# A change to a kernel

A Trainium2 kernel in raw Bass. Each change is traced through the code before it is run; then its result is given, and at the end why.

## The inputs

From the reference program:

~~~python
kernel_name = 'mk_adaln_d1_jaxref_r4_ee35c0'
~~~

The reference program's inputs, by name, type and shape:

~~~text
L0_attn_x: float32 [2, 2048, 256]
L0_attn_Wq: float32 [256, 1024]
L0_attn_Wk: float32 [256, 1024]
L0_attn_Wv: float32 [256, 1024]
L0_attn_Wo: float32 [1024, 256]
L0_ffn_g1: float32 [256]
L0_ffn_g2: float32 [256]
L0_ffn_Wq: float32 [256, 256]
L0_ffn_Wkc: float32 [64, 256]
L0_ffn_Wvc: float32 [64, 256]
L0_ffn_Wo: float32 [256, 256]
L0_ffn_Wr: float32 [8, 256]
L0_ffn_expert_bias: float32 [8]
L0_ffn_sW1: float32 [256, 256]
L0_ffn_sW2: float32 [256, 256]
L0_ffn_sW3: float32 [256, 256]
L0_ffn_eW1: float32 [8, 256, 256]
L0_ffn_eW2: float32 [8, 256, 256]
L0_ffn_eW3: float32 [8, 256, 256]
L0_c: float32 [2, 256]
L0_wmod: float32 [256, 1536]
~~~

## The kernel

This version passes the check below. Parts that the changes do not touch are left out, as marked.

~~~python
from contextlib import ExitStack
import concourse.bass as bass
from concourse import mybir
ALU = mybir.AluOpType
ACT = mybir.ActivationFunctionType
AX = mybir.AxisListType
F32 = mybir.dt.float32
F32R = mybir.dt.float32r
BF16 = mybir.dt.bfloat16
P = 128
D = 256
KD = D // P
NB = 2
SEQ = 2048
TOK = NB * SEQ
CH = 512
CT = CH // P
NC = SEQ // CH
NG = NB * NC
NT = SEQ // P
EPS_LN = 1e-5
EPS_RMS = 1e-6
H1 = 16
DH = 64
WIN = 64
HP = H1 // 2
KW = WIN + P
# ... lines 28 to 31 left out
NE = 8
FF = 256
KF = FF // P
# ... lines 35 to 53 left out
def modulation_rows(nc, sems, block_name, ctx, A, rows, row, plus_one, on_vector):
    sb = lambda n, s, d: ctx.enter_context(nc.sbuf_tensor(block_name + n, s, d))
# ... lines 56 to 89 left out
    def vector(dve):
# ... lines 91 to 95 left out
        for j in range(on_vector):
            for b in range(NB):
                dve.wait_ge(s_mm, n + 1)
                add = 1.0 if plus_one[j] else 0.0
# ... lines 100 to 102 left out
def floor_gate(nc, dve, gate, size, s_g, on=None):
    v = on or nc.vector
    v.tensor_scalar(size, gate, -1.0, 0.25, ALU.mult, ALU.max).then_inc(s_g, 1)
    dve.wait_ge(s_g, 1)
    v.tensor_tensor(size, size, gate, ALU.max).then_inc(s_g, 1)
    dve.wait_ge(s_g, 2)
    v.tensor_scalar(gate, gate, 0.0, 2.0, ALU.is_ge, ALU.mult).then_inc(s_g, 1)
    dve.wait_ge(s_g, 3)
    v.tensor_scalar(gate, gate, -1.0, None, ALU.add).then_inc(s_g, 1)
    dve.wait_ge(s_g, 4)
    v.tensor_tensor(gate, gate, size, ALU.mult).then_inc(s_g, 1)
def newton_rsqrt(nc, dve, root, var, scratch, wait, done):
    nc.vector.tensor_tensor(scratch, root, root, ALU.mult).then_inc(done, 1)
    wait(1)
    nc.vector.scalar_tensor_tensor(out=scratch, in0=var, scalar=-0.5, in1=scratch, op0=ALU.mult, op1=ALU.mult).then_inc(done, 1)
    wait(2)
    nc.vector.scalar_tensor_tensor(out=root, in0=scratch, scalar=1.5, in1=root, op0=ALU.add, op1=ALU.mult).then_inc(done, 1)
    wait(3)
def windowed_attention(nc, sems, A, x1, mv2):
    with ExitStack() as ctx:
        sb = lambda n, s, d: ctx.enter_context(nc.sbuf_tensor("wa_" + n, s, d))
        bank = lambda n: ctx.enter_context(nc.psum_tensor("wa_" + n, [P, 512], F32))
# ... lines 125 to 131 stand in the diff
            raw = c2.enter_context(nc.sbuf_tensor("wa_raw", [P, KD * 3 * H1 * DH], F32))
            raw_o = c2.enter_context(nc.sbuf_tensor("wa_raw_o", [P, HP * D], F32))
            gate_abs = c2.enter_context(nc.sbuf_tensor("wa_gate_abs", [P, NB, D], F32))
            sem = lambda n: sems.take("wa0_" + n)
            s_hi, s_lo, s_id, s_m, s_g, s_g2, s_rows = (sem(n) for n in ("hi", "lo", "id", "m", "g", "g2", "rows"))
            s_w = [sem(f"w{i}") for i in range(5)]
            late = c2.enter_context(nc.sbuf_tensor("wa_late", [P, 3, NB, D], F32))
# ... lines 139 to 147 left out
            def _(sp):
                load(sp)
                for i in range(4):
                    sp.dma_start(raw[:, i * 1536:(i + 1) * 1536],
                                 A["wqkv"].rearrange("p k n -> p (k n)")[:, i * 1536:(i + 1) * 1536]).then_inc(s_w[i], 16)
                sp.dma_start(raw_o[:], A["wo"].rearrange("p h n -> p (h n)")).then_inc(s_w[4], 16)
                sp.wait_ge(s_g2, 5)
                sp.dma_start(A["rows"], late[:]).then_inc(s_rows, 16)
                sp.wait_ge(s_rows, 16)
            @block.scalar
            def _(act):
                mscalar(act)
                for i, (src, (hi, lo)) in enumerate(parts):
                    act.wait_ge(s_w[i], 16)
                    nc.scalar.copy(hi, src).then_inc(s_hi, 1)
# ... lines 163 to 165 left out
            def _(dve):
# ... lines 167 to 170 left out
                for i, (src, (hi, lo)) in enumerate(parts):
                    dve.wait_ge(s_hi, i + 1)
                    nc.vector.tensor_tensor(lo, src, hi.bitcast(F32), ALU.subtract).then_inc(s_lo, 1)
# ... lines 174 to 177 left out
                mtensor(pe)
            @block.gpsimd
            def _(pool):
                nc.gpsimd.memset(ident[:], 0.0).then_inc(s_id, 1)
                nc.gpsimd.memset(mask[:], 0.0).then_inc(s_m, 1)
                pool.wait_ge(s_id, 1)
                nc.gpsimd.affine_select(out=ident[:], in_=ident[:], compare_op=ALU.not_equal, fill=1.0, base=0,
# ... lines 185 to 194 stand in the diff
        xa = sb("xa", [P, CT, D], F32)
        xr = sb("xr", [P, CT, D], F32)
        stats = sb("stats", [P, CT, 6], F32)
# ... lines 198 to 208 stand in the diff
        qq = [sb(f"qq{i}", [P, 2, CH], F32R) for i in range(2)]
        RING = 2 * CT
# ... lines 211 to 230 stand in the diff
        begin_counts(nc, [S[n] for n in PER])
        INIT = 5
        block = ctx.enter_context(nc.Block())
# ... lines 234 to 242 stand in the diff
            def need(name, n, apart=False):
                if isinstance(g, int) and g * PER[name] + n <= 0:
                    return
                eng.wait_ge(S[name], START + g * PER[name] + n)
                if apart or eng is nc.sync:
                    eng.sem_inc(S["carrier"], 1)
            return need
# ... lines 250 to 263 stand in the diff
        BLOCKS = [(0, WIN, 0)] + [(WIN + KW * t, KW if t < CT - 1 else P, P * t) for t in range(CT)]
        @block.sync
        def _(sp):
            def load_x(nxt, m):
                nxt("hT", 0)
                sp.dma_start(xa[:], A["x"][:, bass.ds(m * CT, CT), :]).then_inc(S["x"], 16)
            def load_residual(need, g):
                need("out", 0)
                need("bn2", 0)
                sp.dma_start(xr[:], A["x"][:, bass.ds(g * CT, CT), :]).then_inc(S["xr"], 16)
            def value_halo(need, part):
                need("pv", 8 * part - 8)
                need("vhalo", 16 * part)
                sp.dma_start(v_st[WIN:P, 0, 8 * part:8 * part + 8, :].bitcast(F32),
                             v_st[WIN:P, CT, 8 * part:8 * part + 8, :].bitcast(F32)).then_inc(S["vhalo"], 16)
            def store(need, g):
                need("res2", 0)
                sp.dma_start(x1[:, bass.ds((g - 1) * CT, CT), :], xr[:]).then_inc(S["out"], 16)
            load_x(counts(sp, 0), 0)
            sp.wait_ge(S["init"], INIT)
# ... lines 284 to 295 left out
            store(counts(sp, NG - 1), NG - 1)
            load_residual(counts(sp, NG - 1), NG - 1)
            store(counts(sp, NG), NG)
            sp.wait_ge(S["out"], START + 16 * NG)
        @block.gpsimd
        def _(pool):
            nc.gpsimd.memset(v_st[:, CT, :, :].bitcast(F32), 0.0).then_inc(S["init"], 1)
            nc.gpsimd.memset(v_st[0:WIN, 0, :, :].bitcast(F32), 0.0).then_inc(S["init"], 1)
            nc.gpsimd.memset(k_halo[:].bitcast(F32), 0.0).then_inc(S["init"], 1)
# ... lines 305 to 321 stand in the diff
                nc.gpsimd.tensor_copy(kk[i % 2][:, :, 0:WIN], k_halo[:, i % HP, :, :]).then_inc(S["krest"], 1)
            def halo_out(need, i):
                need("klo", i + 1)
                need("krest", i + 1, apart=True)
                nc.gpsimd.tensor_copy(k_halo[:, i % HP, :, :], kk[i % 2][:, :, CH:CH + WIN]).then_inc(S["ksave"], 1)
# ... lines 327 to 346 stand in the diff
        def _(act):
            def q_hi(need, i):
                need("pq", i + 1)
                need("s", 2 * (i - 1))
                nc.scalar.copy(qq[i % 2][:, 0, :], x_bank("qlo", i)[:]).then_inc(S["qhi"], 1)
            def k_hi(need, i):
                need("pk", i + 1)
                need("s", 2 * (i - 1))
                need("ksave", i - 1)
                nc.scalar.copy(kk[i % 2][:, 0, WIN:], x_bank("klo", i)[:]).then_inc(S["khi"], 1)
            def v_hi(need, n):
# ... lines 358 to 361 left out
                nc.scalar.copy(v_st[:, t + 1, 8 * part:8 * part + 8, 0:DH],
                               x_bank("vlo", n)[:].rearrange("p (h n) -> p h n", h=8)).then_inc(S["vhi"], 1)
            def exp(need, i, t):
                n = CT * i + t
                need("ttr", n + 1)
                for hd in range(2):
                    p = prob[:, n % RING, hd, WIN:]
                    x = nc.scalar.activation(p, p, ACT.Exp, bias=nmax[:, n % RING, hd:hd + 1], scale=-1.0,
                                             accum_out=rsum[:, n % RING, hd:hd + 1])
                x.then_inc(S["exp"], 1)
            def t_hi(need, i, t):
                need("t", CT * i + t + 1)
                need("pv", 2 * (i - 1))
                nc.scalar.copy(pT[i % 2][0][:, :, KW * t:KW * t + KW],
                               b_t[:, 0:2 * KW].rearrange("p (h n) -> p h n", h=2)).then_inc(S["thi"], 1)
# ... lines 377 to 401 stand in the diff
                    o_half(need, w - 3, 0)
                if live(w - 1):
                    exp(need, w - 1, 0)
                if live(w):
                    q_hi(need, w)
                if live(w - 2):
# ... lines 408 to 424 stand in the diff
                    o_half(need, w - 3, 1)
                if live(w - 1):
                    exp(need, w - 1, 3)
                if live(w):
                    for n in VALUES[w][1:]:
# ... lines 430 to 436 stand in the diff
        def _(dve):
            def lo(out, source, hi, sem):
                nc.vector.tensor_tensor(out, source, hi.bitcast(F32), ALU.subtract).then_inc(S[sem], 1)
            def q_lo(need, i):
                need("qhi", i + 1)
                lo(qq[i % 2][:, 1, :], x_bank("qlo", i)[:], qq[i % 2][:, 0, :], "qlo")
            def k_lo(need, i):
                need("khi", i + 1)
                lo(kk[i % 2][:, 1, WIN:], x_bank("klo", i)[:], kk[i % 2][:, 0, WIN:], "klo")
            def v_lo(need, n):
                part, t = n // CT, n % CT
                need("vhi", n + 1)
                lo(v_st[:, t + 1, 8 * part:8 * part + 8, DH:P], x_bank("vlo", n)[:].rearrange("p (h n) -> p h n", h=8),
                   v_st[:, t + 1, 8 * part:8 * part + 8, 0:DH], "vlo")
            def ttr(need, i, t):
                n = CT * i + t
                need("s", 2 * i + t // 2 + 1)
                need("t", n - RING + 1, apart=True)
                m = mask0[:] if t == 0 else mask[:, 1, :]
                for hd in range(2):
                    x = nc.vector.tensor_tensor_reduce(prob[:, n % RING, hd, WIN:], b_s[hd][:, SW * (t % 2):SW * (t % 2) + KW], m,
# ... lines 458 to 467 stand in the diff
                   pT[i % 2][0][:, :, KW * t:KW * t + KW], "tlo")
# ... lines 469 to 478 stand in the diff
                    nc.vector.bn_stats(stats[:, t, :], xa[:, t, :]).then_inc(S["bn"], 1)
            def variances(need):
                for t in range(CT):
                    need("bn", t + 1, apart=True)
                    nc.vector.bn_aggr(mv[:, t, :], stats[:, t, :]).then_inc(S["ag"], 1)
# ... lines 484 to 512 stand in the diff
            def residual_variances(need, g):
                need("mvc", -1)
                for t in range(CT):
                    need("bn2", t + 1 - CT, apart=True)
                    nc.vector.bn_aggr(mv_now[:, t, :], stats2[:, t, :]).then_inc(S["ag2"], 1)
            def keep_variances(need, g):
                need("ag2", 0)
                nc.vector.tensor_copy(mv2[:, bass.ds((g - 1) * CT, CT), :], mv_now[:]).then_inc(S["mvc"], 1)
            def begin(need, g):
# ... lines 522 to 567 stand in the diff
                if w == 6 and live(-1):
# ... lines 569 to 639 stand in the diff
            def scores(need, i, group):
                if group == 0:
                    need("qlo", i + 1)
                    need("klo", i + 1)
                    need("krest", i + 1)
                need("ttr", CT * i + 2 * group)
                for t in (2 * group, 2 * group + 1):
                    for m, (a, e) in enumerate(SPLIT3):
                        for hd in range(2):
                            rows = slice(DH * hd, DH * hd + DH)
# ... lines 650 to 661 left out
            def pv(need, i, hd):
                need("tlo", CT * (i + 1))
                need("oa", 2 * i + hd)
                if i % 4 == 0 and hd == 0:
                    need("vlo", CT * (i // 4 + 1))
                    need("vhalo", 16 * (i // 4 + 1))
                for j, (at, n, to) in enumerate(BLOCKS):
                    for w, wide in ((0, P), (1, DH)):
                        x = nc.tensor.matmul(b_o[0:wide, to:to + n], v_st[:, j, 2 * (i % HP) + hd, 0:wide],
                                             pT[i % 2][w][:, hd, at:at + n], start=(j == 0 and w == 0),
                                             stop=(j == CT and w == 1), skip_group_check=True)
# ... lines 673 to 681 stand in the diff
                                             stop=(i % HP == HP - 1 and n == 2), skip_group_check=True)
                x.then_inc(S["wo"], 1)
# ... lines 684 to 722 stand in the diff
def split_weights(nc, sems, name, sources):
    s_w, s_hi, s_lo = (sems.take(f"{name}_{n}") for n in ("raw", "hi", "lo"))
    loads = sum(len(src[0]) for src in sources)
    def load(sp):
        for drams, raw, hi, lo in sources:
            for dram, at in drams:
                sp.dma_start(at, dram).then_inc(s_w, 16)
    def scalar(act):
        act.wait_ge(s_w, 16 * loads)
        for drams, raw, hi, lo in sources:
            nc.scalar.copy(hi, raw).then_inc(s_hi, 1)
    def vector(dve):
        for i, (drams, raw, hi, lo) in enumerate(sources):
            dve.wait_ge(s_hi, i + 1)
            nc.vector.tensor_tensor(lo, raw, hi.bitcast(F32), ALU.subtract).then_inc(s_lo, 1)
    return load, scalar, vector
def make_ident(nc, pool, ident, s_id):
    nc.gpsimd.memset(ident[:], 0.0).then_inc(s_id, 1)
    pool.wait_ge(s_id, 1)
    nc.gpsimd.affine_select(out=ident[:], in_=ident[:], compare_op=ALU.not_equal, fill=1.0, base=0,
                            pattern=[[-1, P]], channel_multiplier=1).then_inc(s_id, 1)
def latent_attention(nc, sems, A, x1, x2, sum_squares, mv):
    with ExitStack() as ctx:
        sb = lambda n, s, d: ctx.enter_context(nc.sbuf_tensor("la_" + n, s, d))
        wq = [sb(f"wq{s}", [P, KD, H2, P], F32R) for s in ("hi", "lo")]
        wk = [sb(f"wk{s}", [P, KD, P], F32R) for s in ("hi", "lo")]
        wv = [sb(f"wv{s}", [P, KD, D], F32R) for s in ("hi", "lo")]
        wo = [sb(f"wo{s}", [P, H2, D], F32R) for s in ("hi", "lo")]
# ... lines 751 to 754 left out
        rstd, var, newton = (sb(n, [P, TOK // P], F32) for n in ("rstd", "var", "newton"))
        ms, rrms, newton2 = (sb(n, [P, CT], F32) for n in ("ms", "rrms", "newton2"))
        square = sb("square", [P, D], F32)
        xa = sb("xa", [P, CT, D], F32)
        nxT = [sb(f"nxT{s}", [P, KD, CH], F32R) for s in ("hi", "lo")]
        q_st = sb("q_st", [P, H2, SEQ], F32R)
        kk = [sb(f"k{s}", [P, SEQ], F32R) for s in ("hi", "lo")]
        v_st = sb("v_st", [P, KT, P], F32R)
        q_now = sb("q_now", [P, H2, P], F32R)
        prob = sb("prob", [P, H2, SEQ], F32)
# ... lines 765 to 767 left out
        rsum = sb("rsum", [P, H2, 2], F32)
# ... lines 769 to 771 left out
        rinv = sb("rinv", [P, H2], F32)
        pT = [sb(f"pT{s}", [P, KT, 2, P], F32R) for s in ("hi", "lo")]
        oT = [sb(f"oT{s}", [P, H2, P], F32R) for s in ("hi", "lo")]
        b_s = ctx.enter_context(nc.psum_tensor("la_b_s", [P, 4, 512], F32))
        b_t = [ctx.enter_context(nc.psum_tensor(f"la_b_t{i}", [P, 512], F32)) for i in range(2)]
        b_o = ctx.enter_context(nc.psum_tensor("la_b_o", [P, 512], F32))
        b_y = ctx.enter_context(nc.psum_tensor("la_b_y", [P, 512], F32))
        PREP = dict(nx=CT, nT=KD, nhi=KD, nlo=KD, qp=H2, qhi=H2, qlo=H2, kp=1, khi=1, klo=1, vp=2, vhi=2, vlo=2)
        TILE = dict(qn=H2, s=2 * H2, mxp=2 * H2, nm=H2, exp=2 * H2, lev=H2, pt=H2, rt=H2, rc=H2, pn=2 * H2, t=4 * H2, thi=4 * H2,
                    tlo=4 * H2, pv=8, ohi=2, olo=2, y=1, res=1, sqr=1)
        S = {n: sems.take("la_" + n) for n in [*PREP, *TILE, "carrier"]}
# ... lines 783 to 830 left out
                    def need(name, n, apart=False):
                        g = b * NC + c
                        if name in PREP:
                            eng.wait_ge(S[name], START + g * PREP[name] + max(n, 0))
                        else:
                            eng.wait_ge(S[name], START + b * (NT * TILE[name]))
                        if apart or eng is nc.sync:
                            eng.sem_inc(S["carrier"], 1)
# ... lines 839 to 851 left out
        def _(pool):
# ... lines 853 to 864 left out
            def normalise(need, m, h):
                need("lev", m + 1, apart=True)
                nc.gpsimd.tensor_tensor(part[:, h, :], rsum[:, h, :], level[:, h, :], ALU.mult).then_inc(S["pt"], 1)
                need("pt", m + 1, apart=True)
                nc.gpsimd.tensor_tensor(rtot[:, h:h + 1], part[:, h, 0:1], part[:, h, 1:2], ALU.add).then_inc(S["rt"], 1)
                need("rc", m + 1, apart=True)
                for j in range(2):
                    p = prob[:, h, HALF * j:HALF * j + HALF]
                    nc.gpsimd.tensor_scalar(p, p, rinv[:, h:h + 1], level[:, h, j:j + 1], ALU.mult, ALU.mult).then_inc(S["pn"], 1)
            phases(pool, nothing, tile, lambda need, b: normalise(need, -1, H2 - 1))
        @block.scalar
        def _(act):
            def root(part, tiles):
                act.wait_ge(L["var"], part + 1)
                nc.scalar.activation(rstd[:, tiles], var[:, tiles], ACT.Sqrt).then_inc(L["sd"], 1)
# ... lines 880 to 903 left out
            def prep(need, b, c):
                g = b * NC + c + 1
                for h in range(H2):
                    need("qp", h + 1)
                    nc.scalar.activation(q_st[:, h, bass.ds(c * CH, CH)], b_s[:, h, :], ACT.Copy,
                                         scale=float(DH) ** -0.5).then_inc(S["qhi"], 1)
# ... lines 910 to 932 left out
            def exp(need, m, h, j):
# ... lines 934 to 943 left out
            def tile(need, b, n, first):
                for m in (0, 2):
                    before = m == 2 or not first
# ... lines 947 to 985 left out
        def _(dve):
            def lo(out, psum, hi):
                return nc.vector.tensor_tensor(out, psum, hi.bitcast(F32), ALU.subtract)
# ... lines 989 to 991 left out
                    nc.vector.bn_stats(stats[:, t, :], of_tile(NG - 1, t)).then_inc(L["bn"], 1)
# ... lines 993 to 996 left out
            def variances(tiles):
                nc.vector.tensor_scalar(var[:, tiles], mv[:, tiles, 1], EPS_LN, None, ALU.add).then_inc(L["var"], 1)
            def inverse_roots(part, tiles):
                dve.wait_ge(L["sd"], part + 1)
                nc.vector.reciprocal(rstd[:, tiles], rstd[:, tiles]).then_inc(L["rs"], 1)
# ... lines 1002 to 1004 left out
            def normalise(g):
                dve.wait_ge(s_x[g], 16)
                for t in range(CT):
                    n = g * CT + t
                    nc.vector.scalar_tensor_tensor(out=of_tile(g, t), in0=of_tile(g, t), scalar=mv[:, n, 0:1], in1=bc[:, 1, g // NC, :],
                                                   op0=ALU.subtract, op1=ALU.mult).then_inc(L["xn"], 1)
                for t in range(CT):
                    n = g * CT + t
                    dve.wait_ge(L["xn"], n + 1)
                    nc.vector.scalar_tensor_tensor(out=of_tile(g, t), in0=of_tile(g, t), scalar=rstd[:, n:n + 1], in1=bc[:, 0, g // NC, :],
                                                   op0=ALU.mult, op1=ALU.add).then_inc(L["h"], 1)
# ... lines 1016 to 1090 left out
            def o_lo(need, pair, k):
                need("ohi", pair + 1)
                lo(oT[1][:, 2 * k:2 * k + 2, :], b_o[:, 0:2 * P].rearrange("p (h n) -> p h n", h=2),
                   oT[0][:, 2 * k:2 * k + 2, :]).then_inc(S["olo"], 1)
            def add_y(need, b, n):
                need("y", 0)
                at = x2[:, bass.ds(b * NT + n, 1), :].rearrange("p o d -> p (o d)")
                nc.vector.tensor_tensor(at, b_y[:, 0:D], at, ALU.add).then_inc(S["res"], 1)
            def tile(need, b, n, first):
                for m in (0, 2):
                    before = m == 2 or not first
# ... lines 1102 to 1141 left out
        def _(pe):
# ... lines 1143 to 1208 left out
            def pv(need, pair, j):
# ... lines 1210 to 1226 left out
            def tile(need, b, n, first):
                for m in (0, 2):
                    before = m == 2 or not first
# ... lines 1230 to 1269 left out
def experts(nc, sems, A, x1, x2, ms, out):
    TT = TOK // P
    with ExitStack() as ctx:
        sb = lambda n, s, d: ctx.enter_context(nc.sbuf_tensor("ex_" + n, s, d))
        wx = [sb(f"wx{s}", [P, NE + 1, 3 * KD, FF], F32R) for s in ("hi", "lo")]
        xa = sb("xa", [P, TT, D], F32)
# ... lines 1276 to 1280 left out
        wr = [sb(f"wr{s}", [P, KD, NE], F32R) for s in ("hi", "lo")]
        rrms = sb("rrms", [P, TT], F32)
        before = sb("before", [P, P], BF16)
# ... lines 1284 to 1306 left out
        xT = [sb(f"xT{s}", [P, 2, KD, P], F32R) for s in ("hi", "lo")]
        sil = sb("sil", [P, 2, FF], F32)
        hid = sb("hid", [P, 2, FF], F32)
        hT = [sb(f"hT{s}", [P, 2, KF, P], F32R) for s in ("hi", "lo")]
# ... lines 1311 to 1316 left out
        S = {n: sems.take("ex_" + n) for n in
             ("nx xT xhi xlo lgm gu sil hm t2 hhi hlo y ya yd whi wlo step exp cum place table back0 back1 back2 back3 done").split()}
# ... lines 1319 to 1396 left out
        def _(act):
# ... lines 1398 to 1410 left out
            def h_hi(n):
                at_least(act, "t2", n + 1)
                at_least(act, "y", n - 1)
                nc.scalar.copy(hT[0][:, n % 2, :, :].rearrange("p k n -> p (k n)"), b_h[n % 2][:, 0:FF]).then_inc(S["hhi"], 1)
# ... lines 1415 to 1447 left out
        def _(pool):
# ... lines 1449 to 1460 left out
            nc.gpsimd.affine_select(out=before[:], in_=before[:], compare_op=ALU.is_ge, fill=0.0, base=-1,
                                    pattern=[[1, P]], channel_multiplier=-1).then_inc(L["con"], 1)
            nc.gpsimd.affine_select(out=upto[:], in_=upto[:], compare_op=ALU.is_ge, fill=0.0, base=0,
                                    pattern=[[1, NE], [-1, NE]], channel_multiplier=0).then_inc(L["con"], 1)
# ... lines 1465 to 1495 left out
        def _(dve):
# ... lines 1497 to 1507 left out
                v.tensor_tensor(hid[:, n % 2, :], b_gu[n % 2][:, FF:2 * FF], sil[:, n % 2, :], ALU.mult).then_inc(S["hm"], 1)
            def h_lo(n):
                at_least(dve, "hhi", n + 1)
                v.tensor_tensor(hT[1][:, n % 2, :, :].rearrange("p k n -> p (k n)"), b_h[n % 2][:, 0:FF],
                                hT[0][:, n % 2, :, :].rearrange("p k n -> p (k n)").bitcast(F32), ALU.subtract).then_inc(S["hlo"], 1)
# ... lines 1513 to 1517 left out
            at = [0]
# ... lines 1519 to 1643 left out
        def _(pe):
            def rows(xi):
# ... lines 1646 to 1667 left out
            def counts():
                pe.wait_ge(S["step"], 18)
                cum = b_d[:, 256:512].rearrange("p (h t e) -> p h t e", h=NB, e=NE)
                O = taken[:].rearrange("p (h t) e -> p h t e", h=NB)
                nc.tensor.matmul(b_d[:, 256:512], before[:], taken[:].rearrange("p t e -> p (t e)"), start=True, stop=False,
                                 skip_group_check=True)
                for h in range(NB):
                    for t in range(NT - 1):
                        nc.tensor.matmul(cum[:, h, t + 1:, :], ones[:], O[:, h, t:t + 1, :].to_broadcast([P, NT - 1 - t, NE]),
                                         start=False, stop=(t == NT - 2), skip_group_check=True)
                for h in range(NB):
                    for t in range(NT):
                        x = nc.tensor.matmul(b_d[:, NE * h:NE * h + NE], ones[:], O[:, h, t, :], start=False, stop=(t == NT - 1),
                                             skip_group_check=True)
                x.then_inc(S["cum"], 1)
# ... lines 1683 to 1704 left out
            def h_transposes(n):
                at_least(pe, "hm", n + 1)
                at_least(pe, "hlo", n - 1)
                for k in range(KF):
                    x = nc.tensor.transpose(b_h[n % 2][:, P * k:P * k + P], hid[:, n % 2, P * k:P * k + P], ident[:])
                x.then_inc(S["t2"], 1)
# ... lines 1711 to 1763 left out
def program(nc, x, arrays, out):
    A = arrays
    x1 = nc.dram_tensor("x1_scratch", [P, TOK // P, D], F32).ap()
    A["x_sorted"], A["y_sorted"] = ([nc.dram_tensor(f"{n}{h}", [NBLK * P, D], F32).ap() for h in range(NB)]
                                    for n in ("x_sorted", "y_sorted"))
    A["rows"] = nc.dram_tensor("rows_scratch", [P, 3, NB, D], F32).ap()
    by_tile = lambda a: a.rearrange("b (t p) d -> p (b t) d", p=P)
    A["x"] = by_tile(x)
    with (nc.sbuf_tensor("sum_squares", [P, TOK // P], F32) as sum_squares,
          nc.sbuf_tensor("moments", [P, TOK // P, 2], F32) as mv):
# ... lines 1774 to 1776 left out
def latent_and_experts(nc, A, x1, sum_squares, mv, out):
    with nc.sbuf_tensor("x2_resident", [P, TOK // P, D], F32) as x2:
# ... lines 1779 to 1794 left out
~~~

## The check

Each version is built for the chip and then run in the instruction-level simulator with its race detector on. The run must end, and the outputs must be finite and agree with the reference within bounds. A version can fail by a data race, a semaphore race, a deadlock, NaN or inf, wrong values, a read of memory that it has not written, or a refusal by the build. The simulator fills memory that was never written with NaN and refuses most reads of bytes that still belong to an earlier tile.

## Change 1, to the kernel above

~~~diff
--- before.py
+++ after.py
@@ -125,7 +125,7 @@
         wqkv = [sb(f"wqkv{s}", [P, KD, 3 * H1 * DH], F32R) for s in ("hi", "lo")]
         wo = [sb(f"wo{s}", [P, HP, D], F32R) for s in ("hi", "lo")]
         ident = sb("ident", [P, P], F32)
-        mask = sb("mask", [P, NC, KW], BF16)
+        mask = sb("mask", [P, 2, KW], BF16)
         mask0 = sb("mask0", [P, KW], BF16)
         bc = sb("bc", [P, 3, NB, D], F32)
         with ExitStack() as c2:
@@ -185,10 +185,10 @@
                                         pattern=[[-1, P]], channel_multiplier=1).then_inc(s_id, 1)
                 pool.wait_ge(s_m, 1)
                 nc.gpsimd.affine_select(out=mask[:], in_=mask[:], compare_op=ALU.is_ge, fill=NEG, base=0,
-                                        pattern=[[0, NC], [1, KW]], channel_multiplier=-1).then_inc(s_m, 1)
+                                        pattern=[[0, 2], [1, KW]], channel_multiplier=-1).then_inc(s_m, 1)
                 pool.wait_ge(s_m, 2)
                 nc.gpsimd.affine_select(out=mask[:], in_=mask[:], compare_op=ALU.is_ge, fill=NEG, base=WIN,
-                                        pattern=[[0, NC], [-1, KW]], channel_multiplier=1).then_inc(s_m, 1)
+                                        pattern=[[0, 2], [-1, KW]], channel_multiplier=1).then_inc(s_m, 1)
                 pool.wait_ge(s_m, 3)
                 nc.gpsimd.memset(mask[:, 0, 0:WIN], NEG).then_inc(s_m, 1)
                 pool.wait_ge(s_m, 4)
@@ -198,11 +198,12 @@
         mv = sb("mv", [P, CT, 2], F32)
         rstd = sb("rstd", [P, CT], F32)
         var = sb("var", [P, CT], F32)
+        logs = sb("logs", [P, CT], F32)
         gated = sb("gated", [P, 2, D], F32)
         newton = sb("newton", [P, CT], F32)
         stats2 = sb("stats2", [P, CT, 6], F32)
         mv_now = sb("mv_now", [P, CT, 2], F32)
-        hT = [sb(f"hT{s}", [P, KD, CH], F32R) for s in ("hi", "lo")]
+        hT = [[sb(f"hT{i}{s}", [P, KD, CH], F32R) for s in ("hi", "lo")] for i in range(2)]
         v_st = sb("v_st", [P, CT + 1, H1, P], F32R)
         kk = [sb(f"kk{i}", [P, 2, WIN + CH], F32R) for i in range(2)]
         k_halo = sb("k_halo", [P, HP, 2, WIN], F32R)
@@ -211,20 +212,19 @@
         prob = sb("prob", [P, RING, 2, SW], F32)
         nmax = sb("nmax", [P, RING, 2], F32)
         rsum = sb("rsum", [P, RING, 2], F32)
-        rinv = sb("rinv", [P, RING, 2], F32)
         pT = [[sb(f"pT{i}{s}", [P, 2, CT * KW], F32R) for s in ("hi", "lo")] for i in range(2)]
-        half = sb("half", [DH, 2, CH], F32)
+        half = sb("half", [P, CH], F32)
         o_sum = sb("o_sum", [P, CH], F32)
         oT = [sb(f"oT{s}", [P, CH], F32R) for s in ("hi", "lo")]
         b_x = [bank("b_x0"), bank("b_x1")]
         b_s = [bank("b_s0"), bank("b_s1")]
         b_t, b_o = bank("b_t"), bank("b_o")
         b_wo = [bank("b_wo0"), bank("b_wo1")]
-        names = ("nwt x xr bn ag var sd rs xn hm h hT hhi hlo vp vhi vlo vhalo s ttr exp rc pn t thi tlo pv oc oa ohi olo wo "
+        names = ("nwt x xr bn ag var sd rs hm h hT hhi hlo vp vhi vlo vhalo s ttr exp pn t thi tlo pv oc oa ohi olo wo "
                  "pq pk qhi qlo khi klo krest ksave mask res1 res2 out bn2 ag2 mvc init carrier").split()
         S = {n: sems.take("wa_" + n) for n in names}
-        PER = dict(x=16, xr=16, bn=CT, ag=CT, nwt=3, var=1, sd=1, rs=1, xn=CT, hm=CT, h=CT, hT=KD, hhi=KD, hlo=KD,
-                   vp=2 * CT, vhi=2 * CT, vlo=2 * CT, vhalo=32, s=2 * HP, ttr=HP * CT, exp=HP * CT, rc=HP * CT,
+        PER = dict(x=16, xr=16, bn=CT, ag=CT, nwt=3, var=1, sd=1, rs=1, hm=CT, h=CT, hT=KD, hhi=KD, hlo=KD,
+                   vp=2 * CT, vhi=2 * CT, vlo=2 * CT, vhalo=32, s=2 * HP, ttr=HP * CT, exp=HP * CT,
                    pn=HP * CT, t=HP * CT, thi=HP * CT, tlo=HP * CT, pv=2 * HP, oc=2 * HP, oa=2 * HP, ohi=HP, olo=HP, wo=HP,
                    pq=HP, pk=HP, qhi=HP, qlo=HP, khi=HP, klo=HP, krest=HP, ksave=HP,
                    mask=1, res1=CT, res2=CT, out=16, bn2=CT, ag2=CT, mvc=1)
@@ -234,9 +234,9 @@
         SLOTS = HP
         VALUES = [[0], [1], [2, 3], [4], [5], [6], [7], []]
         USES = []
-        for w in range(SLOTS):
+        for w in range(SLOTS - 1):
             USES += [("klo", w), ("qlo", w)] + [("vlo", n) for n in VALUES[w]]
-        USES += [("hlo", k) for k in range(KD)]
+        USES += [("klo", SLOTS - 1), ("hlo", 0), ("qlo", SLOTS - 1), ("hlo", 1)]
         def x_bank(name, n):
             return b_x[USES.index((name, n)) % 2]
         def counts(eng, g):
@@ -250,14 +250,15 @@
         def chunks(eng, begin, slot):
             begin(counts(eng, 0), 0)
             for w in range(SLOTS):
-                slot(counts(eng, 0), counts(eng, 1), 0, w, lambda i: i >= 0, True)
-            with eng.Fori(1, NG - 1) as g:
-                for w in range(SLOTS):
-                    slot(counts(eng, g), counts(eng, g + 1), g, w, lambda i: True, True)
+                slot(counts(eng, 0), counts(eng, 1), 0, 0, w, lambda i: i >= 0, True)
+            with eng.Fori(0, (NG - 2) // 2) as n:
+                for par, g in ((1, 2 * n + 1), (0, 2 * n + 2)):
+                    for w in range(SLOTS):
+                        slot(counts(eng, g), counts(eng, g + 1), g, par, w, lambda i: True, True)
             for w in range(SLOTS):
-                slot(counts(eng, NG - 1), None, NG - 1, w, lambda i: True, False)
+                slot(counts(eng, NG - 1), None, NG - 1, 1, w, lambda i: True, False)
             for w in range(4):
-                slot(counts(eng, NG), None, NG, w, lambda i: i < 0, False)
+                slot(counts(eng, NG), None, NG, 0, w, lambda i: i < 0, False)
         def of_batch(g, row):
             b = (g >> (NC.bit_length() - 1)) & (NB - 1)
             return bc[:, row, bass.ds(b, 1), :].rearrange("p o d -> p (o d)")
@@ -305,17 +306,26 @@
             nc.gpsimd.memset(prob[:, :, :, 0:WIN], 0.0).then_inc(S["init"], 1)
             nc.gpsimd.memset(mask0[:], 0.0).then_inc(S["init"], 1)
             def modulate(nxt, m, t):
-                nxt("xn", t + 1, apart=True)
-                nc.gpsimd.tensor_tensor(xa[:, t, :], xa[:, t, :], of_batch(m, 1), ALU.mult).then_inc(S["hm"], 1)
+                if t == 0:
+                    nxt("nwt", 3, apart=True)
+                nc.gpsimd.scalar_tensor_tensor(out=xa[:, t, :], in0=xa[:, t, :], scalar=mv[:, t, 0:1], in1=of_batch(m, 1),
+                                               op0=ALU.subtract, op1=ALU.mult).then_inc(S["hm"], 1)
                 nxt("hm", t + 1, apart=True)
-                nc.gpsimd.tensor_tensor(xa[:, t, :], xa[:, t, :], of_batch(m, 0), ALU.add).then_inc(S["h"], 1)
+                nc.gpsimd.scalar_tensor_tensor(out=xa[:, t, :], in0=xa[:, t, :], scalar=rstd[:, t:t + 1], in1=of_batch(m, 0),
+                                               op0=ALU.mult, op1=ALU.add).then_inc(S["h"], 1)
             def normalise(need, i, t):
-                need("rc", CT * i + t + 1, apart=True)
+                need("exp", CT * i + t + 1, apart=True)
                 r = (CT * i + t) % RING
-                for hd in range(2):
-                    p = prob[:, r, hd, WIN:]
-                    x = nc.gpsimd.tensor_scalar(p, p, rinv[:, r, hd:hd + 1], 1.0, ALU.mult, ALU.mult)
-                x.then_inc(S["pn"], 1)
+                p = prob[:, r, :, WIN:]
+                nc.gpsimd.tensor_tensor(p, p, rsum[:, r, :].rearrange("p (h o) -> p h o", o=1).to_broadcast([P, 2, KW]),
+                                        ALU.divide).then_inc(S["pn"], 1)
+            def o_lo(need, i):
+                need("ohi", i + 1, apart=True)
+                nc.gpsimd.tensor_tensor(oT[1][:], o_sum[:], oT[0][:].bitcast(F32), ALU.subtract).then_inc(S["olo"], 1)
+            def add_residual(need, t):
+                need("xr", 0)
+                need("res1", t + 1 - CT, apart=True)
+                nc.gpsimd.tensor_tensor(xr[:, t, :], xr[:, t, :], gated[:, t % 2, :], ALU.add).then_inc(S["res2"], 1)
             def halo_in(need, i):
                 need("s", 2 * (i - 1))
                 need("ksave", i + 1 - HP, apart=True)
@@ -327,20 +337,29 @@
             def begin(need, g):
                 for t in range(CT):
                     modulate(need, 0, t)
-            def slot(need, nxt, g, w, live, more):
+            def slot(need, nxt, g, par, w, live, more):
+                if live(w - 4):
+                    o_lo(need, w - 4)
                 if live(w - 1):
                     normalise(need, w - 1, 0)
                 if live(w):
                     halo_in(need, w)
                 if live(w - 1):
                     normalise(need, w - 1, 1)
+                if w == 4 and live(-1):
+                    add_residual(need, 2)
+                    add_residual(need, 3)
+                if live(w - 1):
                     normalise(need, w - 1, 2)
                     normalise(need, w - 1, 3)
                 if live(w):
                     halo_out(need, w)
-                if more and w in (5, 6):
-                    modulate(nxt, g + 1, 2 * (w - 5))
-                    modulate(nxt, g + 1, 2 * (w - 5) + 1)
+                if w == 3 and live(-1):
+                    add_residual(need, 0)
+                    add_residual(need, 1)
+                if more and w in (2, 5):
+                    modulate(nxt, g + 1, 2 * (w // 5))
+                    modulate(nxt, g + 1, 2 * (w // 5) + 1)
             pool.wait_ge(S["init"], INIT)
             chunks(pool, begin, slot)
         @block.scalar
@@ -377,25 +396,29 @@
             def o_half(need, i, hd):
                 need("pv", 2 * i + hd + 1)
                 need("oa", 2 * (i - 1) + hd + 1)
-                nc.scalar.copy(half[:, hd, :], b_o[DH:P, :]).then_inc(S["oc"], 1)
+                nc.scalar.copy(half[DH * hd:DH * hd + DH, :], b_o[DH * (1 - hd):DH * (1 - hd) + DH, :]).then_inc(S["oc"], 1)
             def o_hi(need, i):
                 need("oa", 2 * i + 2)
                 need("wo", i)
                 nc.scalar.copy(oT[0][:], o_sum[:]).then_inc(S["ohi"], 1)
             def root(need):
                 need("var", 1)
-                nc.scalar.activation(rstd[:], var[:], ACT.Sqrt).then_inc(S["sd"], 1)
-            def h_hi(need, k):
+                nc.scalar.activation(logs[:], var[:], ACT.Ln).then_inc(S["sd"], 1)
+                need("sd", 1)
+                nc.scalar.activation(rstd[:], logs[:], ACT.Exp, scale=-0.5).then_inc(S["rs"], 1)
+            def h_hi(need, par, k):
                 need("hT", k + 1)
-                nc.scalar.copy(hT[0][:, k, :], x_bank("hlo", k)[:]).then_inc(S["hhi"], 1)
+                nc.scalar.copy(hT[par][0][:, k, :], x_bank("hlo", k)[:]).then_inc(S["hhi"], 1)
             def begin(need, g):
                 root(need)
                 act.wait_ge(S["init"], INIT)
                 for k in range(KD):
-                    h_hi(need, k)
-            def slot(need, nxt, g, w, live, more):
+                    h_hi(need, 0, k)
+            def slot(need, nxt, g, par, w, live, more):
                 if live(w):
                     k_hi(need, w)
+                if more and w == SLOTS - 1:
+                    h_hi(nxt, 1 - par, 0)
                 if live(w - 2):
                     t_hi(need, w - 2, 0)
                 if live(w - 3):
@@ -408,17 +431,15 @@
                     t_hi(need, w - 2, 1)
                 if live(w - 1):
                     exp(need, w - 1, 1)
+                if more and w == SLOTS - 1:
+                    h_hi(nxt, 1 - par, 1)
                 if live(w - 2):
                     t_hi(need, w - 2, 2)
                 if live(w):
                     for n in VALUES[w][:1]:
                         v_hi(need, n)
-                if more and w == SLOTS - 1:
-                    h_hi(nxt, 0)
                 if live(w - 1):
                     exp(need, w - 1, 2)
-                if more and w == SLOTS - 1:
-                    h_hi(nxt, 1)
                 if live(w - 2):
                     t_hi(need, w - 2, 3)
                 if live(w - 3):
@@ -430,7 +451,7 @@
                         v_hi(need, n)
                 if live(w - 3):
                     o_hi(need, w - 3)
-                if more and w == 2:
+                if more and w == 1:
                     root(nxt)
             chunks(act, begin, slot)
         @block.vector
@@ -458,10 +479,6 @@
                                                        -float(DH) ** -0.5, 3.4e38, ALU.add, ALU.min,
                                                        nmax[:, n % RING, hd:hd + 1])
                 x.then_inc(S["ttr"], 1)
-            def recip(need, i, t):
-                n = CT * i + t
-                need("exp", n + 1)
-                nc.vector.reciprocal(rinv[:, n % RING, :], rsum[:, n % RING, :]).then_inc(S["rc"], 1)
             def t_lo(need, i, t):
                 need("thi", CT * i + t + 1)
                 lo(pT[i % 2][1][:, :, KW * t:KW * t + KW], b_t[:, 0:2 * KW].rearrange("p (h n) -> p h n", h=2),
@@ -469,10 +486,8 @@
             def o_add(need, i, hd):
                 need("oc", 2 * i + hd + 1)
                 need("olo", i)
-                nc.vector.tensor_tensor(o_sum[DH * hd:DH * hd + DH, :], b_o[0:DH, :], half[:, hd, :], ALU.add).then_inc(S["oa"], 1)
-            def o_lo(need, i):
-                need("ohi", i + 1)
-                lo(oT[1][:], o_sum[:], oT[0][:], "olo")
+                rows = slice(DH * hd, DH * hd + DH)
+                nc.vector.tensor_tensor(o_sum[rows, :], b_o[rows, :], half[rows, :], ALU.add).then_inc(S["oa"], 1)
             def moments(need):
                 need("x", 16)
                 for t in range(CT):
@@ -484,29 +499,21 @@
                 need("ag", CT)
                 nc.vector.tensor_scalar(var[:], mv[:, :, 1], EPS_LN, None, ALU.add).then_inc(S["var"], 1)
             def inverse_roots(need):
-                need("sd", 1)
-                nc.vector.reciprocal(rstd[:], rstd[:]).then_inc(S["rs"], 1)
                 need("rs", 1)
                 newton_rsqrt(nc, dve, rstd[:], var[:], newton[:], lambda k: need("nwt", k), S["nwt"])
-            def normalise(need):
-                for t in range(CT):
-                    nc.vector.tensor_scalar(xa[:, t, :], xa[:, t, :], mv[:, t, 0:1], rstd[:, t:t + 1],
-                                            ALU.subtract, ALU.mult).then_inc(S["xn"], 1)
-            def h_lo(need, k):
+            def h_lo(need, par, k):
                 need("hhi", k + 1)
-                lo(hT[1][:, k, :], x_bank("hlo", k)[:], hT[0][:, k, :], "hlo")
-            def first_mask(need, g):
+                lo(hT[par][1][:, k, :], x_bank("hlo", k)[:], hT[par][0][:, k, :], "hlo")
+            def first_mask(need, g, par):
                 need("ttr", 0)
-                nc.vector.tensor_copy(mask0[:], mask[:, bass.ds(g & (NC - 1), 1), :].rearrange("p o d -> p (o d)")).then_inc(S["mask"], 1)
+                at = mask[:, 1, :] if par else mask[:, bass.ds((g >> 1) & 1, 1), :].rearrange("p o d -> p (o d)")
+                nc.vector.tensor_copy(mask0[:], at).then_inc(S["mask"], 1)
                 need("mask", 1)
-            def residual(need, g, t):
+            def gate(need, g, t):
                 need("wo", 0)
-                need("xr", 0)
                 need("res2", t - 1 - CT)
                 nc.vector.tensor_tensor(gated[:, t % 2, :], b_wo[t // 2][:, D * (t % 2):D * (t % 2) + D],
                                         of_batch(g - 1, 2), ALU.mult).then_inc(S["res1"], 1)
-                need("res1", t + 1 - CT)
-                nc.vector.tensor_tensor(xr[:, t, :], xr[:, t, :], gated[:, t % 2, :], ALU.add).then_inc(S["res2"], 1)
             def residual_moments(need, t):
                 need("res2", t + 1 - CT)
                 nc.vector.bn_stats(stats2[:, t, :], xr[:, t, :]).then_inc(S["bn2"], 1)
@@ -522,46 +529,41 @@
                 moments(need)
                 variances(need)
                 inverse_roots(need)
-                normalise(need)
                 dve.wait_ge(S["init"], INIT)
                 for k in range(KD):
-                    h_lo(need, k)
-            def slot(need, nxt, g, w, live, more):
+                    h_lo(need, 0, k)
+            def slot(need, nxt, g, par, w, live, more):
+                if live(w) and w == SLOTS - 1:
+                    k_lo(need, w)
                 if live(w - 1):
                     ttr(need, w - 1, 0)
-                if w == 4 and live(-1):
-                    residual(need, g, 1)
+                if more and w == SLOTS - 1:
+                    h_lo(nxt, 1 - par, 0)
                 if live(w - 2):
                     t_lo(need, w - 2, 0)
                 if live(w - 1):
                     ttr(need, w - 1, 1)
+                if w == 4 and live(-1):
+                    gate(need, g, 2)
                 if live(w - 3):
                     o_add(need, w - 3, 0)
-                if live(w - 1):
-                    recip(need, w - 1, 0)
-                if live(w):
+                if live(w) and w < SLOTS - 1:
                     k_lo(need, w)
                 if live(w - 2):
                     t_lo(need, w - 2, 1)
                 if w == 4 and live(-1):
-                    residual(need, g, 2)
+                    gate(need, g, 3)
                 if live(w - 1):
                     ttr(need, w - 1, 2)
-                    recip(need, w - 1, 1)
-                if w == 4 and live(-1):
-                    residual(need, g, 3)
-                if live(w - 1):
                     ttr(need, w - 1, 3)
                 if w == 0 and live(0):
-                    first_mask(need, g)
+                    first_mask(need, g, par)
+                if more and w == 0:
+                    moments(nxt)
                 if more and w == 1:
-                    moments(nxt)
+                    variances(nxt)
                 if more and w == 2:
-                    variances(nxt)
-                if more and w == 3:
                     inverse_roots(nxt)
-                if more and w == 4:
-                    normalise(nxt)
                 if w == 5 and live(-1):
                     residual_moments(need, 0)
                     residual_moments(need, 1)
@@ -569,71 +571,68 @@
                     residual_variances(need, g)
                 if w == SLOTS - 1 and live(-1):
                     keep_variances(need, g)
+                if live(w) and w == SLOTS - 1:
+                    q_lo(need, w)
+                if more and w == SLOTS - 1:
+                    h_lo(nxt, 1 - par, 1)
                 if live(w - 2):
                     t_lo(need, w - 2, 2)
-                if live(w):
+                if live(w) and w < SLOTS - 1:
                     q_lo(need, w)
-                if more and w == SLOTS - 1:
-                    h_lo(nxt, 0)
                 if live(w - 2):
                     t_lo(need, w - 2, 3)
+                if live(w) and w == 2:
+                    v_lo(need, VALUES[w][0])
                 if live(w - 3):
                     o_add(need, w - 3, 1)
-                if more and w == SLOTS - 1:
-                    h_lo(nxt, 1)
-                if live(w - 1):
-                    recip(need, w - 1, 2)
                 if live(w):
-                    for n in VALUES[w][:1]:
+                    for n in VALUES[w][w == 2:]:
                         v_lo(need, n)
-                if live(w - 1):
-                    recip(need, w - 1, 3)
-                if live(w):
-                    for n in VALUES[w][1:]:
-                        v_lo(need, n)
-                if live(w - 3):
-                    o_lo(need, w - 3)
                 if w == 5 and live(-1):
                     residual_moments(need, 2)
                     residual_moments(need, 3)
                 if w == 3 and live(-1):
-                    residual(need, g, 0)
+                    gate(need, g, 0)
+                    gate(need, g, 1)
             chunks(dve, begin, slot)
-            for t in range(1, CT):
-                residual(counts(dve, NG), NG, t)
+            for t in range(2, CT):
+                gate(counts(dve, NG), NG, t)
         @block.tensor
         def _(pe):
             SPLIT3 = ((0, 0), (0, 1), (1, 0))
             def bank_free(need, name, n):
-                before, k = USES[USES.index((name, n)) - 2]
-                need(before, k + 1)
-            def project(out, col0):
+                at = USES.index((name, n))
+                before, k = USES[at - 2]
+                need(before, k + 1 - (HP if at < 2 and before == "qlo" else 0))
+            def project(par, out, col0):
                 for n, (a, e) in enumerate(SPLIT3):
                     for k in range(KD):
-                        x = nc.tensor.matmul(out, wqkv[a][:, k, col0:col0 + P], hT[e][:, k, :],
+                        x = nc.tensor.matmul(out, wqkv[a][:, k, col0:col0 + P], hT[par][e][:, k, :],
                                              start=(n == 0 and k == 0), stop=(n == 2 and k == KD - 1))
                 return x
-            def pq(need, i):
+            def pq(need, par, i):
                 bank_free(need, "qlo", i)
-                project(x_bank("qlo", i)[:], P * i).then_inc(S["pq"], 1)
-            def pk(need, i):
+                project(par, x_bank("qlo", i)[:], P * i).then_inc(S["pq"], 1)
+            def pk(need, par, i):
                 if i == 0:
                     need("hlo", KD)
                 bank_free(need, "klo", i)
-                project(x_bank("klo", i)[:], H1 * DH + P * i).then_inc(S["pk"], 1)
-            def values(need, n):
+                project(par, x_bank("klo", i)[:], H1 * DH + P * i).then_inc(S["pk"], 1)
+            def values(need, par, n):
                 part, t = n // CT, n % CT
                 bank_free(need, "vlo", n)
                 for x_part, (a, e) in enumerate(SPLIT3):
                     for k in range(KD):
-                        x = nc.tensor.matmul(x_bank("vlo", n)[:], hT[a][:, k, P * t:P * t + P],
+                        x = nc.tensor.matmul(x_bank("vlo", n)[:], hT[par][a][:, k, P * t:P * t + P],
                                              wqkv[e][:, k, 2 * H1 * DH + 512 * part:2 * H1 * DH + 512 * part + 512],
                                              start=(x_part == 0 and k == 0), stop=(x_part == 2 and k == KD - 1))
                 x.then_inc(S["vp"], 1)
             def h_transposes(need, nxt, k):
                 nxt("h", CT)
-                if need is not None:
-                    bank_free(need, "hlo", k)
+                if k == 0 and need is not None:
+                    bank_free(need, "hlo", 0)
+                if k == 1:
+                    bank_free(nxt, "hlo", 1)
                 for t in range(CT):
                     x = nc.tensor.transpose(x_bank("hlo", k)[:, P * t:P * t + P], xa[:, t, P * k:P * k + P], ident[:])
                 x.then_inc(S["hT"], 1)
@@ -673,9 +672,9 @@
                 x.then_inc(S["pv"], 1)
             def out_proj(need, i):
                 need("olo", i + 1)
-                if i == 0:
-                    need("res2", 0)
                 for t in range(CT):
+                    if i == 0 and t % 2 == 0:
+                        need("res1", t + 2 - CT)
                     for n, (a, e) in enumerate(SPLIT3):
                         x = nc.tensor.matmul(b_wo[t // 2][:, D * (t % 2):D * (t % 2) + D], oT[a][:, P * t:P * t + P],
                                              wo[e][:, i % HP, :], start=(i == 0 and n == 0 and t % 2 == 0),
@@ -684,39 +683,39 @@
             def begin(need, g):
                 for k in range(KD):
                     h_transposes(None, need, k)
-            def slot(need, nxt, g, w, live, more):
+            def slot(need, nxt, g, par, w, live, more):
                 if live(w):
-                    pk(need, w)
+                    pk(need, par, w)
                 if live(w - 1):
                     scores(need, w - 1, 0)
+                if more and w == SLOTS - 1:
+                    h_transposes(need, nxt, 0)
                 if live(w - 2):
                     transposes(need, w - 2, 0)
                 if live(w - 3):
                     pv(need, w - 3, 0)
                 if live(w):
-                    pq(need, w)
+                    pq(need, par, w)
                 if live(w - 2):
                     transposes(need, w - 2, 1)
                 if live(w - 1):
                     scores(need, w - 1, 1)
                 if more and w == SLOTS - 1:
-                    h_transposes(need, nxt, 0)
+                    h_transposes(need, nxt, 1)
                 if live(w - 4):
                     out_proj(need, w - 4)
                 if live(w - 2):
                     transposes(need, w - 2, 2)
-                if more and w == SLOTS - 1:
-                    h_transposes(need, nxt, 1)
                 if live(w):
                     for n in VALUES[w][:1]:
-                        values(need, n)
+                        values(need, par, n)
                 if live(w - 3):
                     pv(need, w - 3, 1)
                 if live(w - 2):
                     transposes(need, w - 2, 3)
                 if live(w):
                     for n in VALUES[w][1:]:
-                        values(need, n)
+                        values(need, par, n)
             pe.wait_ge(S["init"], INIT)
             chunks(pe, begin, slot)
 SPLIT3 = ((0, 0), (0, 1), (1, 0))
~~~

### Trace

1. The diff, hunk by hunk.
- `mask` goes from NC to 2 planes, with matching affine patterns.
- `logs` is new, `hT` becomes two pairs, `rinv` goes, and `half` becomes [P, CH].
- The `xn` and `rc` names and counts go.
- The `USES` tail becomes klo7, hlo0, qlo7, hlo1.
- `chunks` passes `par` and pairs its iterations.
- Pool: `modulate` normalises in two fused ops, `normalise` divides by `rsum`, and `o_lo` and `add_residual` arrive.
- ACT: `half` rows by head, `root` as Ln then Exp, `h_hi` by parity and earlier.
- DVE: `recip`, `o_lo` and `normalise` go, `residual` becomes `gate`, and the tail starts at t=2.
- PE: parity, `bank_free`, `res1` waits in `out_proj`, and earlier h transposes.

2. Does the space hold? `hT` adds 8192 bytes and `logs` 16; `half` frees 2048, `mask` 768 and `rinv` 64.
   - Weights, ident, masks and bc: 49152+16384+512+768+384+6144 = 73344.
   - xa, xr, stats, mv, rstd, var, logs, gated, newton, stats2, mv_now: 10560, giving 83904.
   - hT 16384, v_st 40960, kk 9216, k_halo 4096, qq 8192: 162752.
   - prob (SW=256) 16384, nmax and rsum 128, pT 24576: 203840.
   - half 2048, o_sum 2048, oT 4096: 212032.
   - The two outer tensors add 384, giving 212416.

   The Trainium skill's SBUF page gives about 208 KiB usable. This fits by about 400 bytes, which also covers small padding of the 16-byte tensors.

3. Mask: the planes needed are the first-chunk one and the ordinary one. `par` 1 is an odd chunk and takes plane 1. For even g, `(g >> 1) & 1` gives 0 at g=0 and 4 and 1 at g=2 and 6. With NC=4 the batches start at 0 and 4, so the choice is right.

4. Loop: NG=8, so Fori runs n=0..2 with g=1,2, then 3,4, then 5,6; g=0 and g=7 are peeled. Parity matches g in each.

5. Could x_bank be overwritten too early? `USES` has 22 entries for w=0..6, then klo7 (22), hlo0 (23), qlo7 (24), hlo1 (25). The length 26 is even, so parity carries over.
   - hlo0 waits for vlo7, and hlo1 waits for hlo0 through `nxt`.
   - klo0 wraps to qlo7 and asks `qlo` 8-8=0 of this chunk, which means all eight of the previous one. qlo0 wraps to hlo1 and asks `hlo` 2 of this chunk.

   Each refill has its wait.

6. `hT[1 - par]` is rewritten at w=7. Its last PE readers belong to the previous chunk, before the transposes that raise `hT`. The Trainium skill's TensorE page has matmuls completing in program order, so `need("hT", k + 1)` covers them.

7. `half`: for hd=0 rows 0:64 take `b_o[64:128]` and are added to `b_o[0:64]`. For hd=1 rows 64:128 take `b_o[0:64]` and are added to `b_o[64:128]`. Both give the same two-part sum. `pv` waits for `oa`, so no bank overlap appears.

8. Pool reads `mv` and `rstd` late: can DVE rewrite them first? `load_x` for the next chunk waits for `hT`, which follows `h` of all four tiles. `moments` waits for that load, and `ag`, `var`, `rs` and `nwt` follow it. The rewrite is ordered behind the reads. `root` waits for `sd` between Ln and Exp.

9. `normalise` waits for `exp` n+1 and divides by `rsum[:, r, :]` broadcast over KW, all in SBUF. The slot is reused only after `t`, which follows `pn`. No missing order here.

10. The residual pairing in a middle chunk, g=3:
   - DVE at w=3 runs `gate` 0 and 1; Pool at the end of w=3 runs `add_residual` 0 and 1.
   - DVE at w=4 runs `gate` 2, needing `res2` of tile 0, and `gate` 3, needing tile 1. Pool at w=4 runs `add_residual` 2 and 3.
   - PE's `out_proj` for i=0 waits for `res1` 2 before bank 0 and `res1` 4 before bank 1. DVE reaches gate 3 after `t_lo` 1, whose transposes PE issued earlier.

   No cycle forms in the steady state.

11. Does the drain after the last chunk complete the same four tiles? `chunks` ends with
`for w in range(4): slot(counts(eng, NG), None, NG, 0, w, lambda i: i < 0, False)`, so w is 0, 1, 2, 3.
   - On Pool, `if w == 3 and live(-1)` fires and adds tiles 0 and 1.
   - `if w == 4 and live(-1)` holds tiles 2 and 3, and w=4 never occurs with g=NG.
   - On DVE a tail exists: `for t in range(2, CT): gate(counts(dve, NG), NG, t)`.
   - On Pool the printed text goes from `chunks(pool, begin, slot)` straight to `@block.scalar`. No tail stands there.

12. Count `res2`, whose only increment is now in `add_residual`. At g=0 `live(-1)` is false, giving 0. For g=1..7 each chunk gives 4, so 28. At g=8 it gives 2. The final value is START+30.

13. Who waits for more? Sync ends with `store(counts(sp, NG), NG)`, whose `need("res2", 0)` asks for START + 8*4 = START+32. It never arrives. The following `sp.wait_ge(S["out"], START + 16 * NG)` stands behind it, so the block never ends. DVE's last gates need only START+29 and START+30, so they finish and supply no further `res2`. Before the change DVE's own tail raised `res2` for tiles 1 to 3; that work moved to Pool without its final half.

14. Weighing: the traced bank, parity and reuse orders close. The space total is tight but fits, and the new Pool operands all lie in SBUF. The missing Pool adds for tiles 2 and 3 of the last chunk leave `res2` two short on every schedule. The forecast is a hang with the sync engine waiting on `res2`.

Verdict before the run: it deadlocks (chance of passing: 3 in 100).

### Result

The version was refused by the build.

~~~text
ValueError: I-380: Engine Pool is invalid for TensorScalarPtr instruction. Must be DVE. A scalar_tensor_tensor runs only on the Vector engine (DVE), and the compiler refuses the program. Use nc.vector.scalar_tensor_tensor
  line 364, in _: chunks(pool, begin, slot)
  line 251, in chunks: begin(counts(eng, 0), 0)
  line 339, in begin: modulate(need, 0, t)
  line 311, in modulate: nc.gpsimd.scalar_tensor_tensor(out=xa[:, t, :], in0=xa[:, t, :], scalar=mv[:, t, 0:1], in1=of_batch(m, 1),
~~~

## Trying a fix

The build refuses `nc.gpsimd.scalar_tensor_tensor`, reached at line 311 from `begin`: its instruction runs on DVE only. Change 1 moved the normalisation into Pool's `modulate` as two such fused ops; the second, with `rstd` and `of_batch(m, 0)`, has the same fault. Pool needs forms already used there: a two-pointer `tensor_scalar`, then `tensor_tensor` multiply and add. Three dependent ops need a second count between them, so `xn` returns with CT per chunk, raised and awaited by Pool. This keeps the work off DVE, which the change intended. Steps 11 to 13 also found a hang the refusal hides: the drain ends at w=3, so tiles 2 and 3 never raise `res2`, START+30 against START+32. Pool needs a tail matching DVE's.

~~~diff
--- before.py
+++ after.py
@@ -221,8 +221,8 @@
         b_t, b_o = bank("b_t"), bank("b_o")
         b_wo = [bank("b_wo0"), bank("b_wo1")]
-        names = ("nwt x xr bn ag var sd rs hm h hT hhi hlo vp vhi vlo vhalo s ttr exp pn t thi tlo pv oc oa ohi olo wo "
+        names = ("nwt x xr bn ag var sd rs xn hm h hT hhi hlo vp vhi vlo vhalo s ttr exp pn t thi tlo pv oc oa ohi olo wo "
                  "pq pk qhi qlo khi klo krest ksave mask res1 res2 out bn2 ag2 mvc init carrier").split()
         S = {n: sems.take("wa_" + n) for n in names}
-        PER = dict(x=16, xr=16, bn=CT, ag=CT, nwt=3, var=1, sd=1, rs=1, hm=CT, h=CT, hT=KD, hhi=KD, hlo=KD,
+        PER = dict(x=16, xr=16, bn=CT, ag=CT, nwt=3, var=1, sd=1, rs=1, xn=CT, hm=CT, h=CT, hT=KD, hhi=KD, hlo=KD,
                    vp=2 * CT, vhi=2 * CT, vlo=2 * CT, vhalo=32, s=2 * HP, ttr=HP * CT, exp=HP * CT,
                    pn=HP * CT, t=HP * CT, thi=HP * CT, tlo=HP * CT, pv=2 * HP, oc=2 * HP, oa=2 * HP, ohi=HP, olo=HP, wo=HP,
@@ -309,9 +309,10 @@
                 if t == 0:
                     nxt("nwt", 3, apart=True)
-                nc.gpsimd.scalar_tensor_tensor(out=xa[:, t, :], in0=xa[:, t, :], scalar=mv[:, t, 0:1], in1=of_batch(m, 1),
-                                               op0=ALU.subtract, op1=ALU.mult).then_inc(S["hm"], 1)
+                nc.gpsimd.tensor_scalar(xa[:, t, :], xa[:, t, :], mv[:, t, 0:1], rstd[:, t:t + 1],
+                                        ALU.subtract, ALU.mult).then_inc(S["xn"], 1)
+                nxt("xn", t + 1, apart=True)
+                nc.gpsimd.tensor_tensor(xa[:, t, :], xa[:, t, :], of_batch(m, 1), ALU.mult).then_inc(S["hm"], 1)
                 nxt("hm", t + 1, apart=True)
-                nc.gpsimd.scalar_tensor_tensor(out=xa[:, t, :], in0=xa[:, t, :], scalar=rstd[:, t:t + 1], in1=of_batch(m, 0),
-                                               op0=ALU.mult, op1=ALU.add).then_inc(S["h"], 1)
+                nc.gpsimd.tensor_tensor(xa[:, t, :], xa[:, t, :], of_batch(m, 0), ALU.add).then_inc(S["h"], 1)
             def normalise(need, i, t):
                 need("exp", CT * i + t + 1, apart=True)
@@ -363,4 +364,6 @@
             pool.wait_ge(S["init"], INIT)
             chunks(pool, begin, slot)
+            for t in range(2, CT):
+                add_residual(counts(pool, NG), t)
         @block.scalar
         def _(act):
~~~

Every Pool op in `modulate` now has a form this engine already ran, with `xn`, `hm` and `h` each raised CT times per chunk. The Pool tail brings `res2` to START+32, while DVE's gates 2 and 3 need only 29 and 30, so no cycle forms. No bytes are added. The remaining risk is a refusal hidden behind this one: `ALU.divide` on Pool, the loop expressions in `2 * n`, or an order resting on the left-out sync lines. Chance of passing: 72 in 100.

The patched version was refused by the build.

~~~text
AssertionError: tensor_tensor on nc.gpsimd: divide with in0 dt.float32, in1 dt.float32 and out dt.float32 has no Pool-engine datapath: with a floating-point out the Pool engine runs only pow, or add, subtract and mult on floating-point inputs (neuron-cc: NCC_IBIR766 "the Pool engine only supports pow/add/subtract/mult for float TensorTensor", or NCC_IXCG966 / NCC_IXCG083 when in0 is a 32- or 64-bit integer); use nc.vector.tensor_tensor
  line 365, in _: chunks(pool, begin, slot)
  line 253, in chunks: slot(counts(eng, 0), counts(eng, 1), 0, 0, w, lambda i: i >= 0, True)
  line 345, in slot: normalise(need, w - 1, 0)
  line 321, in normalise: nc.gpsimd.tensor_tensor(p, p, rsum[:, r, :].rearrange("p (h o) -> p h o", o=1).to_broadcast([P, 2, KW]),
~~~

### A second try, on top of the first

The first try's cause holds: `begin` now builds, and line 253 has moved on to the slots, where another refusal shows. Its tail for `res2` is not yet run. Line 321, in Pool's `normalise`, divides `p` by `rsum` broadcast; in a float `tensor_tensor` Pool has only pow, add, subtract and mult. Change 1 set it off by dropping DVE's `recip` with `rinv` and `rc`. The inverse can be made elsewhere and its completion counted. DVE can invert `rsum` in place after `exp` and raise `rc`; Pool waits for `rc` and multiplies, still in one broadcast op, and `rinv` stays gone. Reuse is ordered: the next write of the slot by `exp` follows `ttr`, which waits for `t`, which likely follows `pn`. No other printed line has a divide.

~~~diff
--- before.py
+++ after.py
@@ -221,9 +221,9 @@
         b_t, b_o = bank("b_t"), bank("b_o")
         b_wo = [bank("b_wo0"), bank("b_wo1")]
-        names = ("nwt x xr bn ag var sd rs xn hm h hT hhi hlo vp vhi vlo vhalo s ttr exp pn t thi tlo pv oc oa ohi olo wo "
+        names = ("nwt x xr bn ag var sd rs xn hm h hT hhi hlo vp vhi vlo vhalo s ttr exp rc pn t thi tlo pv oc oa ohi olo wo "
                  "pq pk qhi qlo khi klo krest ksave mask res1 res2 out bn2 ag2 mvc init carrier").split()
         S = {n: sems.take("wa_" + n) for n in names}
         PER = dict(x=16, xr=16, bn=CT, ag=CT, nwt=3, var=1, sd=1, rs=1, xn=CT, hm=CT, h=CT, hT=KD, hhi=KD, hlo=KD,
-                   vp=2 * CT, vhi=2 * CT, vlo=2 * CT, vhalo=32, s=2 * HP, ttr=HP * CT, exp=HP * CT,
+                   vp=2 * CT, vhi=2 * CT, vlo=2 * CT, vhalo=32, s=2 * HP, ttr=HP * CT, exp=HP * CT, rc=HP * CT,
                    pn=HP * CT, t=HP * CT, thi=HP * CT, tlo=HP * CT, pv=2 * HP, oc=2 * HP, oa=2 * HP, ohi=HP, olo=HP, wo=HP,
                    pq=HP, pk=HP, qhi=HP, qlo=HP, khi=HP, klo=HP, krest=HP, ksave=HP,
@@ -316,9 +316,9 @@
                 nc.gpsimd.tensor_tensor(xa[:, t, :], xa[:, t, :], of_batch(m, 0), ALU.add).then_inc(S["h"], 1)
             def normalise(need, i, t):
-                need("exp", CT * i + t + 1, apart=True)
+                need("rc", CT * i + t + 1, apart=True)
                 r = (CT * i + t) % RING
                 p = prob[:, r, :, WIN:]
                 nc.gpsimd.tensor_tensor(p, p, rsum[:, r, :].rearrange("p (h o) -> p h o", o=1).to_broadcast([P, 2, KW]),
-                                        ALU.divide).then_inc(S["pn"], 1)
+                                        ALU.mult).then_inc(S["pn"], 1)
             def o_lo(need, i):
                 need("ohi", i + 1, apart=True)
@@ -483,4 +483,8 @@
                                                        nmax[:, n % RING, hd:hd + 1])
                 x.then_inc(S["ttr"], 1)
+            def recip(need, i, t):
+                n = CT * i + t
+                need("exp", n + 1)
+                nc.vector.reciprocal(rsum[:, n % RING, :], rsum[:, n % RING, :]).then_inc(S["rc"], 1)
             def t_lo(need, i, t):
                 need("thi", CT * i + t + 1)
@@ -551,4 +555,6 @@
                 if live(w - 3):
                     o_add(need, w - 3, 0)
+                if live(w - 1):
+                    recip(need, w - 1, 0)
                 if live(w) and w < SLOTS - 1:
                     k_lo(need, w)
@@ -559,4 +565,5 @@
                 if live(w - 1):
                     ttr(need, w - 1, 2)
+                    recip(need, w - 1, 1)
                     ttr(need, w - 1, 3)
                 if w == 0 and live(0):
@@ -589,4 +596,7 @@
                 if live(w - 3):
                     o_add(need, w - 3, 1)
+                if live(w - 1):
+                    recip(need, w - 1, 2)
+                    recip(need, w - 1, 3)
                 if live(w):
                     for n in VALUES[w][w == 2:]:
~~~

Pool now runs only mult, add and subtract on float tensors, and `rc` rises 32 times per chunk, once for each `exp`. No bytes are added. Each `recip` stands behind the `ttr` that its `exp` needs, and ACT reaches that `exp` without a later DVE step of the slot, so no cycle should form. What remains is the paired loop, first built only now, the unrun drain tail, and orders in the left-out sync lines. Chance of passing: 77 in 100.

The patched version passed the check.

The patched version passes, so the patch cures both refusals for the check; it was not run on a chip. It gives up the two-op fusion in `modulate` and brings back DVE's `recip`. The fused pair could instead go to `nc.vector`, as in the later `normalise(g)`.

No run tested the `res2` tail alone. The order of `t` after `pn` rests on left-out lines. "Pool now runs only mult, add and subtract on float tensors" is false: Pool also runs `memset`, `tensor_copy` and `affine_select` there.

## Why change 1 failed

Two rules decide the case, and both come from the build's messages: `scalar_tensor_tensor` runs only on the Vector engine, and a float `tensor_tensor` on Pool has no divide. Before the change DVE did the normalisation and the reciprocal, and Pool only multiplied and added the results.

Pointer scalars are not the obstacle: the repaired `tensor_scalar` takes two of them on Pool and passes. The first refusal falls on the form with one scalar and a second tensor.

On a chip. The build refuses this version, so no program exists and nothing reaches a chip.

The trace in hindsight. Step 8 visited `modulate` only for ordering, and step 14 closed its operands with "the new Pool operands all lie in SBUF". That tests the memory and never asks whether Pool may issue `scalar_tensor_tensor`; legality on the engine was assumed. The printed code gave a warning, though not the rule: every other visible `scalar_tensor_tensor`, in `newton_rsqrt` and in the later `normalise(g)`, is on `nc.vector`, while the old Pool code used `tensor_tensor` and `tensor_scalar`. The refusal comes before any run, so it outranks a hang.

Step 9 likewise closed the broadcast `ALU.divide` on Pool by memory and order only, and the first try left it in place. The second build refused it.

Steps 11 to 13 recount correctly: 28 + 2 gives START+30 against the START+32 that the last `store` asks. That hang is a further fault that no run showed, because the build stopped first. The patched version adds the two missing `add_residual` calls after Pool's `chunks`.

To carry over. When a change moves or fuses work onto another engine, check that the engine may issue each new instruction with its ALU operation and dtypes, apart from where its operands lie. On `nc.gpsimd` a `scalar_tensor_tensor` and a float `tensor_tensor` divide are refused here, while `tensor_scalar` with two pointer scalars is accepted.
